# A change to a kernel

A Trainium2 kernel in raw Bass. Each change is traced through the code before it is run; then its result is given, and at the end why.

## The inputs

From the reference program:

~~~python
kernel_name = 'mk_early_fusion_d2_tok_img256_r4_ecc6dc'
~~~

The reference program's inputs, by name, type and shape:

~~~text
x: float32 [8, 1, 1024, 64]
txt: float32 [8, 32, 64]
L0_tok_d_gamma_batched: float32 [1024, 1024]
L0_tok_Wq: float32 [64, 64]
L0_tok_bq: float32 [64]
L0_tok_Wk: float32 [64, 64]
L0_tok_bk: float32 [64]
L0_tok_Wv: float32 [64, 64]
L0_tok_bv: float32 [64]
L0_tok_Wo: float32 [64, 64]
L0_tok_bo: float32 [64]
L0_tok_prelu_a: float32 []
L0_attn_qkv_w: float32 [64, 192]
L0_attn_qkv_b: float32 [192]
L0_attn_proj_w: float32 [64, 64]
L0_attn_proj_b: float32 [64]
L0_attn_rpb_table: float32 [127, 8]
L0_ffn_gate_w: float32 [64, 16]
L0_ffn_gate_b: float32 [16]
L0_ffn_w1: float32 [16, 64, 128]
L0_ffn_b1: float32 [16, 128]
L0_ffn_w2: float32 [16, 128, 64]
L0_ffn_b2: float32 [16, 64]
L0_ffn_gamma: float32 [64]
L0_ffn_beta: float32 [64]
L1_attn_Wq: float32 [64, 64]
L1_attn_Wkv: float32 [128, 64]
L1_attn_Wproj: float32 [64, 64]
L1_attn_bproj: float32 [64]
L1_ffn_ln1_w: float32 [64]
L1_ffn_ln2_w: float32 [64]
L1_ffn_wq: float32 [64, 64]
L1_ffn_wk: float32 [32, 64]
L1_ffn_wv: float32 [32, 64]
L1_ffn_wo: float32 [64, 64]
L1_ffn_router_w: float32 [8, 64]
L1_ffn_w1: float32 [8, 170, 64]
L1_ffn_w2: float32 [8, 64, 170]
L1_ffn_w3: float32 [8, 170, 64]
~~~

## The kernel

This version passes the check below. Parts that the changes do not touch are left out, as marked.

~~~python
from contextlib import ExitStack
import numpy as np
import concourse.bass as bass
from concourse import mybir
F32 = mybir.dt.float32
BF16 = mybir.dt.bfloat16
U32 = mybir.dt.uint32
ALU = mybir.AluOpType
ACT = mybir.ActivationFunctionType
AX = mybir.AxisListType
P = 128
B = 8
TX = 1024
TT = 32
N = TX + TT
C = 64
NT = 9
FULL = 8
NPAD = NT * P
BANK = 512
# ... lines 21 to 24 left out
class Names:
    def __init__(self, nc, ctx, const, stage):
        self.nc, self.ctx, self.const, self.stage = nc, ctx, const, stage
        self.side = ("left", "right")[const["building"] % 2]
    def sb(self, name, shape, dt=F32):
        return self.ctx.enter_context(self.nc.sbuf_tensor(f"{self.stage}_{name}", shape, dt, side=self.side))
    def sems(self, *names):
        held, made = self.const["held"][self.const["building"]]
        new = [held.enter_context(self.nc.semaphore(f"{self.stage}_{n}")) for n in names]
        made.extend(new)
        return new
    def pool_dma(self, const, n):
        return [const["ctx"].enter_context(self.nc.semaphore(f"{self.stage}_pool_dma{i}")) for i in range(n)]
# ... lines 38 to 92 left out
    parts = const["early"].get((no + 1, who), {})
    if slot in parts:
# ... lines 95 to 106 left out
def apart(eng, const):
    eng.sem_inc(const["passed"], 1)
def build_constants(pool, const):
    zeroed, made = const["zeroed"], const["made"]
    pool.memset(const["eye"][:, :], 0.0).then_inc(zeroed, 1)
    pool.memset(const["eye16"][:, :], 0.0).then_inc(zeroed, 1)
    pool.wait_ge(zeroed, 2)
# ... lines 114 to 116 left out
def at_least(eng, sem, value):
    if not isinstance(value, int) or value > 0:
        eng.wait_ge(sem, value)
def by_two(eng, step):
    step(0, 0, True, False)
    for it in range(0, (B - 2) // 2):
        for u in range(2):
            step(it * 2 + (1 + u), (1 + u) % 2, False, False)
    step(B - 1, (B - 1) % 2, False, True)
# ... lines 126 to 131 left out
def arrived(eng, sems, b, par, n=1):
    eng.wait_ge(sems[par], (b // 2 + 1) * 16 * n if isinstance(b, int) else (b - par) * 8 * n + 16 * n)
def token_mix(nc, a, const, ps, h_out):
    nt = FULL
# ... lines 136 to 138 left out
    place = {"activate": 1, "y_turn": 2, "x_turn": 3, "qk": 5, "v": 9, "rest": 7, "stack": 10}
    ACC, SIDE = (2, 3), (5, 6, 7)
    QK_BANK, V_BANK = (7, 5, 6, 7), 5
    with ExitStack() as ctx:
        nm = Names(nc, ctx, const, "mix")
        gam = nm.sb("gam", [P, nt, TX])
        gamT = nm.sb("gamT", [P, nt, TX])
# ... lines 146 to 154 left out
        x = nm.sb("x", [P, 2, nt, C])
        xrest = nm.sb("xrest", [P, nt, C])
        xs = nm.sb("xs", [P, nt, 4, C], BF16)
        x1 = nm.sb("x1", [P, TX], BF16)
        x2 = nm.sb("x2", [P, TX], BF16)
        hi2 = nm.sb("hi2", [P, 2, BANK], BF16)
        rest2 = nm.sb("rest2", [P, 4, BANK])
        mid2 = nm.sb("mid2", [P, 2, BANK], BF16)
        q1 = nm.sb("q1", [P, 2, TX], BF16)
        q2 = nm.sb("q2", [P, 2, TX], BF16)
        kA = nm.sb("kA", [P, 2, TX], BF16)
# ... lines 166 to 176 stand in the diff
                 "yt_mm", "res_made", "stored", "txt_out")
        S = dict(zip(names, nm.sems(*names)))
        x_in = nm.sems("x_in0", "x_in1")
        gam_in = nm.sems("gam_in0", "gam_in1")
        GT = (*range(0, NS, 2), *range(1, NS, 2))
        block = const["block"]
        h_img = h_out.rearrange("(b n) c -> b n c", n=N)
        def beside(b, par, first, last, n, end_parts, front_parts):
            for at, part in end_parts:
                if at == n and not first:
                    part(b - 1, 1 - par)
# ... lines 188 to 204 left out
        def _(sp):
            enter(sp, const, "sp")
            def load(b, par):
                sp.dma_start(x[:, par, :, :], a["x"][bass.ds(b, 1), 0].rearrange("b (t p) c -> p (b t) c", p=P))\
                    .then_inc(x_in[par], 16)
            load(0, 0)
            for i in range(nt):
                sp.dma_start(gam[:, i, :], a["L0_tok_d_gamma_batched"][i * P:(i + 1) * P, :]).then_inc(gam_in[i // 4], 16)
# ... lines 213 to 217 left out
            sp.wait_ge(S["rest_made"], 1)
            load(2, 0)
            sp.dma_start(h_img[:, TX:N, :], a["txt"]).then_inc(S["txt_out"], 16)
            for it in range(0, (B - 4) // 2):
                for u in range(2):
                    b = it * 2 + u
                    store(b)
                    sp.wait_ge(S["rest_made"], b + 2)
                    load(b + 3, (u + 1) % 2)
            sp.wait_ge(S["rest_made"], B - 2)
# ... lines 228 to 233 left out
        def _(pool):
            enter(pool, const, "pool")
            def front(b, par):
                pool.wait_ge(S["hi_made"], b + 1)
                pool.tensor_tensor(xrest[:, :, :], x[:, par, :, :], xs[:, :, 0, :], ALU.subtract).then_inc(S["rest_made"], 1)
                pool.wait_ge(S["mid_made"], b + 1)
                pool.tensor_tensor(xs[:, :, 2, :], xrest[:, :, :], xs[:, :, 1, :], ALU.subtract).then_inc(S["low_made"], 1)
# ... lines 241 to 306 left out
            def step(b, par, first, last):
                for n in range(NS):
                    scores(b, par, n + 2, last)
                    if n % 2:
                        weigh(b, par, n // 2)
                    beside(b, par, first, last, n, end_parts, front_parts)
# ... lines 313 to 344 left out
        def _(act):
# ... lines 346 to 359 left out
            def front(b, par):
# ... lines 361 to 366 left out
                def mid(i):
                    act.wait_ge(S["qrest_made"], b * 4 + i + 1)
                    dst = mid2[:, i, :] if i < 2 else kB[:, par, (i % 2) * BANK:(i % 2 + 1) * BANK]
                    act.activation(dst, rest2[:, i, :], ACT.Identity).then_inc(S["qmid_made"], 1)
                for i in range(4):
                    act.wait_ge(S["qk_mm"], b * 4 + i + 1)
                    dst = hi2[:, i, :] if i < 2 else kA[:, par, (i % 2) * BANK:(i % 2 + 1) * BANK]
# ... lines 374 to 388 left out
            def step(b, par, first, last):
                if not first:
                    end(b - 1, 1 - par)
                    end_rows(b - 1, 1 - par)
                if not last:
                    front(b + 1, 1 - par)
                if b + 2 < B:
                    split(b + 2, par)
# ... lines 397 to 423 left out
        def _(dve):
            enter(dve, const, "dve")
            def rest(i):
                def part(b, par):
                    dve.wait_ge(S["qhi_made"], b * 4 + i + 1)
                    src = hi2[:, i, :] if i < 2 else kA[:, par, (i % 2) * BANK:(i % 2 + 1) * BANK]
# ... lines 430 to 447 left out
            def values(b, par):
                dve.wait_ge(S["v_mm"], b + 1)
                dve.tensor_tensor(v[:, par, :, :], ps[:, V_BANK, :].rearrange("p (t c) -> p t c", c=C),
                                  bv[:, :].unsqueeze(1).broadcast_to([P, nt, C]), ALU.add).then_inc(S["v_made"], 1)
            def activate(b, par):
                dve.wait_ge(S["y_cp"], b + 1)
                dve.tensor_scalar(neg[:, :], y[:, :], 0.0, slope[:, 0:1], ALU.min, ALU.mult).then_inc(S["neg_made"], 1)
                dve.wait_ge(S["neg_made"], b + 1)
                at_least(dve, S["yt_mm"], b)
                dve.scalar_tensor_tensor(yact[:, :], y[:, :], 0.0, neg[:, :], ALU.max, ALU.add).then_inc(S["y_act"], 1)
# ... lines 458 to 460 left out
            def step(b, par, first, last):
                for n in range(NS):
                    dve.wait_ge(S["s_mm"], b * NS + n + 1)
                    at_least(dve, S["pv_mm"], b * nt + n // 2 - 1)
                    dve.tensor_tensor(g[:, n % 4, :], ps[:, n % 2, :], gamT[:, n // 2, (n % 2) * BANK:(n % 2 + 1) * BANK],
                                      ALU.mult).then_inc(S["g_made"], 1)
                    beside(b, par, first, last, n, end_parts, front_parts)
# ... lines 468 to 470 left out
            dve.tensor_tensor(wr[:, :], wf[:, :], wA[:, :], ALU.subtract).then_inc(S["wr_made"], 1)
            dve.wait_ge(S["wb_made"], 1)
            dve.tensor_tensor(wC[C:P, :], wr[C:P, :], wB[C:P, :], ALU.subtract).then_inc(S["wc_made"], 1)
# ... lines 474 to 480 left out
            for i in range(4):
                rest(i)(0, 0)
# ... lines 483 to 492 left out
            by_two(dve, step)
# ... lines 494 to 497 left out
def ln_scale(dve, stats, var, rstd, sq, sems, k, n):
    var_made, root_made, rstd_made = sems
    dve.tensor_scalar(var[:, 0:n], stats[:, 0:n, 1], LN_EPS, None, ALU.add).then_inc(var_made, 1)
    dve.wait_ge(root_made, k + 1)
    dve.reciprocal(rstd[:, 0:n], sq[:, 0:n]).then_inc(rstd_made, 1)
def heads_prep(nc, a, const, ps, h_in, qt_d, kt_d, v_d, vt_d):
    H, D = 8, 8
    R = 64
    with ExitStack() as ctx:
        nm = Names(nc, ctx, const, "pre")
        h = nm.sb("h", [P, 2, NT, C])
        bst = nm.sb("bst", [P, NT, 6])
        stats = nm.sb("stats", [P, NT, 2])
# ... lines 511 to 524 stand in the diff
        t126r = nm.sb("t126r", [P, 2, H])
        (w_in, w_scaled, zeroed, ones_set, t_in, t_split, consts_set, st_made, agg_made, var_made, tail_set, half_set,
         rstd_made, xn_made, xt_mm, xt_cp, qkv_mm, hi_made, rest_made, qmid_made, kmid_made, low_made, qt_mm, qt_cp, kt_cp,
         tail_cp, vt_made, q_out, k_out, vt_out) = nm.sems(
            "w_in", "w_scaled", "zeroed", "ones_set", "t_in", "t_split", "consts_set", "st_made", "agg_made",
            "var_made", "tail_set", "half_set", "rstd_made", "xn_made", "xt_mm", "xt_cp", "qkv_mm", "hi_made", "rest_made",
# ... lines 531 to 536 stand in the diff
        def tiles(m):
            return 2 if m < NB - 1 else 1
        def parts(x, m, slot0, n, step=1):
            t = x[:, 2 * m:2 * m + tiles(m), :].rearrange("p t (h r) -> p (t h) r", r=R)
            t = t[:, :, (1 + slot0) * D:7 * D].rearrange("p a (s d) -> p a s d", d=D)
            return t[:, :, 0:(n - 1) * step + 1:step, :]
        arrived_rows = const["ready_of"][const["building"] - 1]
        def ready(sp, b):
            for x in (q_out, k_out, vt_out):
                sp.wait_ge(x, 16 * (b + 1))
            sp.wait_ge(v_out[b % 2], 16 * (b // 2 + 1))
        const["ready_of"][const["building"]] = ready
        def load(sp, b, par):
            arrived_rows(sp, b)
            src = h_b[bass.ds(b, 1), :, :]
            sp.dma_start(h[:, par, 0:FULL, :], src[:, 0:TX, :].rearrange("b (t p) c -> p (b t) c", p=P)).then_inc(h_in_s[par], 16)
            for r in (0, TT):
                sp.dma_start(h[r:r + TT, par, FULL, :], src[:, TX:N, :].rearrange("b n c -> (b n) c")).then_inc(h_in_s[par], 16)
        def measure(dve, b, par):
            arrived(dve, h_in_s, b, par, 3)
            for t in range(NT):
                st = dve.bn_stats(bst[:, t, :], h[:, par, t, :])
            st.then_inc(st_made, 1)
            dve.wait_ge(st_made, b + 1)
            apart(dve, const)
            for t in range(NT):
                st = dve.bn_aggr(stats[:, t, :], bst[:, t, :])
            st.then_inc(agg_made, 1)
            dve.wait_ge(agg_made, b + 1)
            dve.tensor_scalar(var[:, :], stats[:, :, 1], LN_EPS, None, ALU.add).then_inc(var_made, 1)
# ... lines 567 to 575 stand in the diff
            sp.dma_start(w[0:C, :], a["L0_attn_qkv_w"]).then_inc(w_in, 16)
            sp.dma_start(w[C:C + 1, :], a["L0_attn_qkv_b"].rearrange("(o c) -> o c", o=1)).then_inc(w_in, 16)
            sp.dma_start(t126[:, :], a["L0_attn_rpb_table"][126:127, :].broadcast_to([P, H])).then_inc(t_in, 16)
            load(sp, 1, 1)
        const["early"][const["building"], "dve"] = {1: lambda dve: measure(dve, 0, 0), 2: lambda dve: norm(dve, 0, 0)}
        yield fetch
        @block.sync
# ... lines 583 to 668 stand in the diff
                    if c >= 3:
                        if c % 2:
                            pe.wait_ge(qt_cp, b * 4 + (c - 3) // 2 + 1)
# ... lines 672 to 719 stand in the diff
                                        ps[s * TT:(s + 1) * TT, 3 + NB - 1, 2 * C:3 * C]
                                        .rearrange("p (h d) -> p h d", d=D)[:, s:H:2, :], ACT.Identity)
# ... lines 722 to 803 stand in the diff
    stage = "cau"
    U = 4
    PPB = kt_d.shape[1]
    pairs = B * PPB
    RM = 96
    MR = 8
    D = 16
    DV = D + 1
    RING, MRING, QT = 4, 3, 3
    groups = []
    for t in range(3):
# ... lines 815 to 821 left out
    group_of = [n for n, (_, g) in enumerate(groups) for _ in g]
    third_last = [max(n for n, (t, _) in enumerate(groups) if t == x) for x in range(3)]
    maxes = []
    for j in range(FULL):
        n = -(-(j + 1) * P // BANK)
# ... lines 827 to 830 left out
    side = ([("max", 1, m) for m in range(AHEAD, NM)] + [("max", 2, m) for m in range(BETWEEN)]
            + [("turn", 1, w) for w in range(QT)] + [("max", 2, m) for m in range(BETWEEN, AHEAD)])
    assert len(side) % MRING == 0
    cut = [len(side) * c // NU for c in range(NU + 1)]
    with ExitStack() as ctx:
        nm = Names(nc, ctx, const, stage)
        qT = nm.sb("qT", [P, U, 2, N], BF16)
        kT = nm.sb("kT", [P, U, N], BF16)
# ... lines 839 to 848 left out
        (set_up, mpart_set, ms_set, mask_set, s_mm, p_made, pv_mm, o_cp, mx_mm, mx_red, m_row, m_hi, m_r1, m_mid, c_made,
         t_mm, t_cp) = nm.sems(
# ... lines 851 to 853 left out
        loads = nm.sems("load0", "load1", "load2", "load3")
# ... lines 855 to 870 left out
        def load(sp, it, u):
            bi, pp = pair_of(it, u)
            if pp == 0:
                arrived_heads(sp, (it * U + u) // PPB)
            for dst, src in ((qT[:, u, :, :], qt_d[bi, pp].rearrange("b w p n -> p (b w) n")),
                             (kT[:, u, :], kt_d[bi, pp].rearrange("b p n -> (b p) n")),
                             (v[:, u, :, :, :], v_d[bi, pp].rearrange("b p (t s d) -> (b p) t s d", t=NT, s=2)),
                             (vt[:, u, :, :], vt_d[bi].rearrange("b p (h d) -> (b p) h d", d=32)[:, 2 * pp:2 * pp + 2, :])):
                sp.dma_start(dst, src).then_inc(loads[u], 16)
# ... lines 880 to 895 left out
        def _(pool):
# ... lines 897 to 905 left out
            def step(it):
                for u in range(U):
                    pool.wait_ge(o_cp, (it * U + u + 1) * 3)
                    for g in range(4):
                        s, par = g // 2, g % 2
                        bi, pp = pair_of(it, u)
                        r = (2 * pp + s) * DV
                        dst = o_d[bi, par, r:r + DV, :].rearrange("b p n -> (b p) n")
                        pool.dma_start(dst, o[32 * g:32 * g + DV, u % 2, :]).then_inc(stored[u % 2], 16)
# ... lines 915 to 917 left out
        def _(pe):
# ... lines 919 to 948 left out
            def turn(w, slot):
                bank = ps[:, 4 + slot, :].bitcast(BF16)
                if w == QT - 1:
                    mm = pe.transpose(bank[:, 0:2 * TT], ms[0:2 * TT, FULL, 0:P], eye[0:2 * TT, 0:2 * TT])
                else:
                    for t in range(FULL):
                        mm = pe.transpose(bank[:, t * P:(t + 1) * P], ms[:, t, w * P:(w + 1) * P], eye[:, :])
                mm.then_inc(t_mm, 1)
            def side_step(it, u, pos, last):
# ... lines 958 to 960 left out
                k, slot = it * U + u, (u + ahead) % U
# ... lines 962 to 1106 left out
            def step(it, last):
                for u in range(U - 1 if last else U):
                    make(it * U + u + 1, (u + 1) % U)
# ... lines 1110 to 1112 left out
def attend_heads(nc, a, const, ps, qt_d, kt_d, v_d, vt_d, o_d, corner):
# ... lines 1114 to 1117 left out
    D = 8
    DV = D + 1
# ... lines 1120 to 1135 left out
    with ExitStack() as ctx:
        nm = Names(nc, ctx, const, stage)
        qT = nm.sb("qT", [P, U, N], BF16)
        mz = nm.sb("mz", [P, 2, NT, P], BF16)
        kT = nm.sb("kT", [P, U, N], BF16)
# ... lines 1141 to 1225 left out
        def _(pool):
# ... lines 1227 to 1231 left out
            def step(it):
                for u in range(U):
                    pool.wait_ge(o_cp, (it * U + u + 1) * 3)
                    for g in range(4):
                        s, par = g // 2, g % 2
                        r = (2 * u + s) * DV
                        dst = o_d[bass.ds(it, 1), par, r:r + DV, :].rearrange("b p n -> (b p) n")
                        pool.dma_start(dst, o[32 * g:32 * g + DV, u % 2, :]).then_inc(stored[u % 2], 16)
# ... lines 1240 to 1242 left out
        def _(pe):
# ... lines 1244 to 1276 left out
            def turn(w, u, pos):
# ... lines 1278 to 1285 left out
            def side_step(it, u, pos, last):
# ... lines 1287 to 1289 left out
                k, slot = it * U + u, (u + ahead) % U
# ... lines 1291 to 1442 left out
            def step(it, last):
                for u in range(U - 1 if last else U):
                    make(it * U + u + 1)
# ... lines 1446 to 1449 left out
def project(nc, a, const, ps, stage, heads, D, o_d, w_in_d, bias_d, res_d, h_out, least=None):
    NO = o_d.shape[1]
    DV = D + 1
    HR = heads * DV
    OB, RB = 3, 4
    with ExitStack() as ctx:
        nm = Names(nc, ctx, const, stage)
# ... lines 1457 to 1464 left out
        res = nm.sb("res", [P, RB, NT, C])
# ... lines 1466 to 1479 left out
        parts = ((0, C), (C, HR))
        arrived_heads = const["ready_of"][const["building"] - 1]
        def load(eng, b):
            arrived_heads(eng, b)
            at_least(eng, S["sum_made" if NO == 2 else "ot_mm"], b - OB + 1)
            for r0, r1 in parts:
                eng.dma_start(o[r0:r1, b % OB, :, :], o_d[bass.ds(b, 1), :, r0:r1, :].rearrange("b e r n -> r (b e) n"))\
                    .then_inc(o_in[b % OB], 16)
# ... lines 1488 to 1557 left out
        def _(pe):
            enter(pe, const, "pe")
            def front(b, par):
# ... lines 1561 to 1565 left out
                for t in range(NT):
                    src = osum[:, par, t * P:t * P + rows(t)] if NO == 2 else o[:, b % OB, 0, t * P:t * P + rows(t)]
# ... lines 1568 to 1570 left out
            def turn(b, par):
# ... lines 1572 to 1665 left out
def moe(nc, a, const, ps, stage, relu, E, h_in, outer, h_out, gate_w, gate_b, norm_w, w1_d, b1_d, w3_d, w2_d, b2_d,
# ... lines 1667 to 1683 left out
    with ExitStack() as ctx:
        nm = Names(nc, ctx, const, stage)
# ... lines 1686 to 1699 left out
        stats = nm.sb("stats", [P, MT, 2])
        var = nm.sb("var", [P, MT])
        half = nm.sb("half", [P, MT])
        rstd = nm.sb("rstd", [P, MT])
        cen = nm.sb("cen", [P, MT, C])
        xn = nm.sb("xn", [P, 2, MT, C])
# ... lines 1706 to 1734 left out
        res = nm.sb("res", [P, MT, C])
# ... lines 1736 to 1744 left out
        WB, SIDE, ACC = 4, 6, 7
# ... lines 1746 to 1772 left out
        def load(sp, k, par):
            arrived_rows(sp, ((k + 1) * MN - 1) // N)
            for s in range(2):
                sp.dma_start(tiles_of(h[:, par, :, :], s), rows_of(h_in, k, s)).then_inc(h_sem[par], 16)
# ... lines 1777 to 1801 left out
        def norm(dve, j, par):
# ... lines 1803 to 1806 left out
                dve.tensor_tensor(xn[:, par, :, :], cen[:, :, :], scale, ALU.mult).then_inc(S["xn_made"], 1)
            else:
                dve.tensor_tensor(cen[:, :, :], h[:, par, :, :], scale, ALU.mult).then_inc(S["cen_made"], 1)
# ... lines 1810 to 1875 left out
        def _(pool):
# ... lines 1877 to 1888 left out
            def root(j, par):
                pool.wait_ge(S["var_made"], j + 1)
                pool.tensor_tensor(rstd[:, :], var[:, :], half[:, :], ALU.pow).then_inc(S["rstd_made"], 1)
# ... lines 1892 to 1907 left out
            def step(k, par, first, last):
                for n in range(NH):
                    beside(k, par, first, last, n, end_parts, route_parts)
                    if last and n == 7:
                        early(pool, const, "pool", 1)
# ... lines 1913 to 2069 left out
        def _(dve):
            enter(dve, const, "dve")
            def top_(j, par):
                made(dve, j, "lg_mm")
                got = ps[:, SIDE, 0:MT * E].rearrange("p (t e) -> p t e", e=E)
# ... lines 2075 to 2174 left out
            def step(k, par, first, last):
                for n in range(NH):
                    m, r = hr(n), (par * NH + n) % RING
                    src, bank = act1, WB
                    dve.wait_ge(S["act_made"], k * NH + n + 1)
                    dve.wait_ge(S["wb_mm"], k * NH + n + 1)
                    if not relu:
# ... lines 2182 to 2185 left out
                        src, bank = sw, 2
# ... lines 2187 to 2214 left out
def expert_units(nc, a, const, ps, stage, h_in, outer, h_out, gate_w, norm_w, w1_d, w3_d, w2_d, sel_d):
    E, EP, E3 = 8, 4, 24
    UN = 3 * EP
# ... lines 2218 to 2234 left out
    with ExitStack() as ctx:
        nm = Names(nc, ctx, const, stage)
# ... lines 2237 to 2248 left out
        rstd = nm.sb("rstd", [P, MT])
        cen = nm.sb("cen", [P, MT, C])
        xn = nm.sb("xn", [P, 2, MT, C])
# ... lines 2252 to 2274 left out
        res = nm.sb("res", [P, MT, C])
# ... lines 2276 to 2288 left out
        def at(step, offset):
            j, rest = divmod(step - offset, UN)
# ... lines 2291 to 2304 left out
        def load(sp, j, par):
            arrived_rows(sp, (j * 2 * EN + 2 * en(j) - 1) // N)
            for s in range(2):
                sp.dma_start(tiles_of(h[:, par, :, :], j, s), rows_of(h_in, j, s)).then_inc(h_sem[par], 16)
        def stats(dve, j):
# ... lines 2310 to 2351 left out
        def _(pool):
# ... lines 2353 to 2360 left out
            def norm(j):
# ... lines 2362 to 2393 left out
        def _(pe):
# ... lines 2395 to 2429 left out
            def first(n):
# ... lines 2431 to 2602 left out
def linear_attn(nc, a, const, ps, h_in, o_d):
    H, D = 8, 8
    DV = D + 1
    with ExitStack() as ctx:
        nm = Names(nc, ctx, const, "lin")
        h = nm.sb("h", [P, 2, NT, C])
        bst = nm.sb("bst", [P, NT, 6])
        stats = nm.sb("stats", [P, NT, 2])
        var = nm.sb("var", [P, NT])
        half = nm.sb("half", [P, NT])
        rstd = nm.sb("rstd", [P, NT])
        xn = nm.sb("xn", [P, NT, C])
# ... lines 2615 to 2640 left out
        def load(sp, b, par):
            arrived_rows(sp, b)
            bi = bass.ds(b, 1)
            sp.dma_start(h[:, par, 0:FULL, :], h_b[bi, 0:TX, :].rearrange("b (t p) c -> p (b t) c", p=P)).then_inc(h_sem[par], 16)
            sp.dma_start(h[0:TT, par, FULL, :], h_b[bi, TX:N, :].rearrange("b n c -> (b n) c")).then_inc(h_sem[par], 16)
        def made(dve, k, name):
            dve.wait_ge(S[name], k + 1)
        def measure(dve, b, par):
# ... lines 2649 to 2659 left out
        def norm(dve, b, par):
            made(dve, b, "rstd_made")
            at_least(dve, S["xt_mm"], b * 3)
            for t in range(NT):
                dve.tensor_scalar(xn[:, t, :], h[:, par, t, :], stats[:, t, 0:1], rstd[:, t:t + 1], ALU.subtract,
                                  ALU.mult).then_inc(S["xn_made"], 1)
        def root(pool, b):
            pool.wait_ge(S["var_made"], b + 1)
            pool.tensor_tensor(rstd[:, :], var[:, :], half[:, :], ALU.pow).then_inc(S["rstd_made"], 1)
            pool.wait_ge(S["rstd_made"], b + 1)
# ... lines 2670 to 2690 left out
            def step(b, par, more):
                if more:
                    sp.wait_ge(S["xn_made"], (b + 1) * NT)
                    load(sp, b + 2, par)
# ... lines 2695 to 2711 left out
            def turn(b):
                for t in range(NT):
                    pe.wait_ge(S["xn_made"], b * NT + t + 1)
                    apart(pe, const)
                    mm = pe.transpose(ps[0:C, 3 + t // 4, (t % 4) * P:(t % 4) * P + rows(t)], xn[0:rows(t), t, :],
                                      const["eye"][0:rows(t), 0:rows(t)])
                    if t % 4 == 3 or t == NT - 1:
                        mm.then_inc(S["xt_mm"], 1)
# ... lines 2720 to 2751 left out
            def copy_turned(b):
                at_least(act, S["q_mm"], b * 3)
                for c in range(3):
                    n = min(4 * P, N - 4 * c * P)
                    act.wait_ge(S["xt_mm"], b * 3 + c + 1)
                    act.activation(xT[:, 4 * c * P:4 * c * P + n], ps[0:C, 3 + c, 0:n], ACT.Identity)\
                        .then_inc(S["xt_cp"], 1)
# ... lines 2759 to 2814 left out
def causal_prep(nc, a, const, ps, h_in, u_d, qt_d, kt_d, v_d, vt_d):
    HQ, HK, D = 4, 2, 16
    HR = HQ + HK
    with ExitStack() as ctx:
        nm = Names(nc, ctx, const, "cpr")
        h = nm.sb("h", [P, 2, NT, C])
        bst = nm.sb("bst", [P, NT, 6])
        stats = nm.sb("stats", [P, NT, 2])
# ... lines 2823 to 2825 left out
        rstd = nm.sb("rstd", [P, 2, NT])
# ... lines 2827 to 2829 left out
        xn = nm.sb("xn", [P, NT, C])
        nw = nm.sb("nw", [C, 1])
        cen = nm.sb("cen", [P, NT, C])
# ... lines 2833 to 2842 left out
        qs = nm.sb("qs", [P, NT, HQ, P], BF16)
        ks = nm.sb("ks", [P, NT, HK, P], BF16)
        qT = nm.sb("qT", [P, 2, HQ, N], BF16)
        kT = nm.sb("kT", [P, 2, HK, N], BF16)
# ... lines 2847 to 2860 left out
        XT, QKV, TURN = 0, 2, 5
# ... lines 2862 to 2869 left out
        def slots(x, slot0, n, step=1):
# ... lines 2871 to 2878 left out
        def load(sp, b, par):
            arrived_rows(sp, b)
            bi = bass.ds(b, 1)
            sp.dma_start(h[:, par, 0:FULL, :], h_b[bi, 0:TX, :].rearrange("b (t p) c -> p (b t) c", p=P)).then_inc(h_sem[par], 16)
            for r in (0, TT):
                sp.dma_start(h[r:r + TT, par, FULL, :], h_b[bi, TX:N, :].rearrange("b n c -> (b n) c")).then_inc(h_sem[par], 16)
# ... lines 2885 to 3030 left out
            def root(b):
                act.wait_ge(S["var_made"], b + 1)
                act.activation(sq[:, 0, :], var[:, 0, :], ACT.Sqrt).then_inc(S["root_made"], 1)
# ... lines 3034 to 3208 left out
    tiles = -(-hidden // P)
# ... lines 3210 to 3217 left out
    rest = np.zeros((rows_, experts_, C), np.float32)
# ... lines 3219 to 3258 left out
def program(nc, a, out):
    with ExitStack() as ctx:
        ps = ctx.enter_context(nc.psum_tensor("ps", [P, 8, BANK], F32))
        const = {
            "eye": ctx.enter_context(nc.sbuf_tensor("eye", [P, P], F32)),
            "eye16": ctx.enter_context(nc.sbuf_tensor("eye16", [P, P], BF16)),
            "ctx": ctx,
            "passed": ctx.enter_context(nc.semaphore("passed")),
            "tidied": ctx.enter_context(nc.semaphore("tidied")),
            "zeroed": ctx.enter_context(nc.semaphore("cst_zeroed")),
            "made": ctx.enter_context(nc.semaphore("cst_made")),
# ... lines 3270 to 3275 left out
        qt_d = dram("qt_d", [B, 4, P, N], BF16)
        kt_d = dram("kt_d", [B, 4, P, N], BF16)
# ... lines 3278 to 3336 left out
~~~

## The check

Each version is built for the chip and then run in the instruction-level simulator with its race detector on. The run must end, and the outputs must be finite and agree with the reference within bounds. A version can fail by a data race, a semaphore race, a deadlock, NaN or inf, wrong values, a read of memory that it has not written, or a refusal by the build. The simulator fills memory that was never written with NaN and refuses most reads of bytes that still belong to an earlier tile.

## Change 1, to the kernel above

~~~diff
--- before.py
+++ after.py
@@ -166,11 +166,9 @@
         kB = nm.sb("kB", [P, 2, TX], BF16)
         kC = nm.sb("kC", [P, 2, TX], BF16)
         v = nm.sb("v", [P, 2, nt, C])
-        g = nm.sb("g", [P, 4, BANK])
-        y = nm.sb("y", [P, BANK])
-        neg = nm.sb("neg", [P, BANK])
-        yact = nm.sb("yact", [P, BANK])
-        res = nm.sb("res", [P, nt, C])
+        g = gam[:, 0:2, :].rearrange("p a (b n) -> p (a b) n", b=2)
+        y, neg = gam[:, 2, 0:BANK], gam[:, 2, BANK:2 * BANK]
+        yact, res = gam[:, 3, 0:BANK], gam[:, 3, BANK:2 * BANK].rearrange("p (t c) -> p t c", c=C)
         names = ("w_in", "gt_mm", "gt_cp", "gt_cp_act", "wv_mm", "wv_cp", "wa_made", "wr_made", "wb_made", "wc_made",
                  "hi_made", "rest_made", "mid_made", "low_made", "xt_mm", "xt_cp", "qk_mm", "qhi_made", "qrest_made",
                  "qmid_made", "stacks_made", "v_mm", "v_made", "s_mm", "g_made", "pv_mm", "y_cp", "neg_made", "y_act",
@@ -511,14 +509,15 @@
         var = nm.sb("var", [P, NT])
         half = nm.sb("half", [P, NT])
         rstd = nm.sb("rstd", [P, NT])
+        cen = nm.sb("cen", [P, NT, C])
         xn = nm.sb("xn", [P, NT, C])
         xT = nm.sb("xT", [C + 1, NPAD])
         w = nm.sb("w", [C + 1, 3 * C])
-        qs = nm.sb("qs", [P, NT, H * R], BF16)
-        ks = nm.sb("ks", [P, NT, H * R], BF16)
+        qs, ks = ([x[:, i, :, :] for i in range(2)] for x in (nm.sb("qs", [P, 2, NT, H * R], BF16),
+                                                              nm.sb("ks", [P, 2, NT, H * R], BF16)))
         rest = nm.sb("rest", [P, 5, 2, 2 * C])
         qT = nm.sb("qT", [P, 4, N], BF16)
-        kT = nm.sb("kT", [P, 4, N], BF16)
+        kT = nm.sb("kT", [P, 2, 4, N], BF16)
         v = nm.sb("v", [P, 2, H // 2, NT, 2, D + 1])
         vt = nm.sb("vt", [64, H, D + 1])
         t126 = nm.sb("t126", [P, H])
@@ -531,6 +530,7 @@
             "qmid_made", "kmid_made", "low_made", "qt_mm", "qt_cp", "kt_cp", "tail_cp", "vt_made", "q_out", "k_out", "vt_out")
         h_in_s = nm.sems("h_in0", "h_in1")
         v_out = nm.sems("v_out0", "v_out1")
+        (cen_made,) = nm.sems("cen_made")
         block = const["block"]
         h_b = h_in.rearrange("(b n) c -> b n c", n=N)
         NB = 5
@@ -567,9 +567,11 @@
         def norm(dve, b, par):
             dve.wait_ge(rstd_made, b + 1)
             at_least(dve, xt_mm, b * 3)
-            for t in range(NT):
-                dve.tensor_scalar(xn[:, t, :], h[:, par, t, :], stats[:, t, 0:1], rstd[:, t:t + 1], ALU.subtract,
-                                  ALU.mult).then_inc(xn_made, 1)
+            dve.tensor_tensor(cen[:, :, :], h[:, par, :, :], stats[:, :, 0:1].broadcast_to([P, NT, C]), ALU.subtract)\
+                .then_inc(cen_made, 1)
+            dve.wait_ge(cen_made, b + 1)
+            dve.tensor_tensor(xn[:, :, :], cen[:, :, :], rstd[:, :].unsqueeze(2).broadcast_to([P, NT, C]), ALU.mult)\
+                .then_inc(xn_made, 1)
         def fetch(sp):
             sp.wait_ge(tail_set, 1)
             load(sp, 0, 0)
@@ -583,86 +585,93 @@
         def _(sp):
             enter(sp, const, "sp")
             first_loads(sp, const)
-            sp.wait_ge(xn_made, NT)
-            load(sp, 2, 0)
-            def step(b, par):
-                if b == 3:
+            for b in range(2):
+                sp.wait_ge(cen_made, b + 1)
+                load(sp, b + 2, b)
+            def store_turned(b, par):
+                sp.wait_ge(qt_cp, b * 4 + 4)
+                apart(sp, const)
+                sp.wait_ge(tail_cp, b * 2 + 2)
+                sp.dma_start(qt_d[bass.ds(b, 1)].rearrange("b u p n -> p (b u) n"), qT[:, :, :]).then_inc(q_out, 16)
+                sp.wait_ge(kt_cp, b * 4 + 4)
+                sp.dma_start(kt_d[bass.ds(b, 1)].rearrange("b u p n -> p (b u) n"), kT[:, par, :, :]).then_inc(k_out, 16)
+            for b in range(B):
+                par = b % 2
+                if b == 4:
                     ahead(sp, const)
-                if b + 3 < B:
-                    sp.wait_ge(xn_made, (b + 2) * NT)
-                    load(sp, b + 3, 1 - par)
+                if b > 0:
+                    store_turned(b - 1, 1 - par)
                 sp.wait_ge(hi_made, (b + 1) * NB)
                 sp.wait_ge(vt_made, b + 1)
                 sp.dma_start(v_d[bass.ds(b, 1)].rearrange("b p n -> (b p) n"),
                              v[:, par, :, :, :, :].rearrange("p u t s d -> p (u t s d)")).then_inc(v_out[par], 16)
                 sp.dma_start(vt_d[bass.ds(b, 1)].rearrange("b p n -> p (b n)"), vt[:, :, :].rearrange("p h d -> p (h d)")).then_inc(vt_out, 16)
-                sp.wait_ge(qt_cp, b * 4 + 4)
-                apart(sp, const)
-                sp.wait_ge(tail_cp, b * 2 + 2)
-                sp.dma_start(qt_d[bass.ds(b, 1)].rearrange("b u p n -> p (b u) n"), qT[:, :, :]).then_inc(q_out, 16)
-                sp.wait_ge(kt_cp, b * 4 + 4)
-                sp.dma_start(kt_d[bass.ds(b, 1)].rearrange("b u p n -> p (b u) n"), kT[:, :, :]).then_inc(k_out, 16)
-            for b in range(B):
-                step(b, b % 2)
+                if b + 4 < B:
+                    sp.wait_ge(cen_made, b + 3)
+                    load(sp, b + 4, par)
+            store_turned(B - 1, (B - 1) % 2)
         @block.gpsimd
         def _(pool):
             enter(pool, const, "pool")
             pool.memset(h[:, :, FULL, :], 0.0).then_inc(tail_set, 1)
             pool.memset(half[:, :], -0.5).then_inc(half_set, 1)
-            pool.memset(qs[:, :, :], 0.0).then_inc(zeroed, 1)
-            pool.memset(ks[:, :, :], 0.0).then_inc(zeroed, 1)
+            for x in (*qs, *ks):
+                pool.memset(x, 0.0).then_inc(zeroed, 1)
             pool.wait_ge(half_set, 1)
             def root(b):
                 pool.wait_ge(var_made, b + 1)
                 pool.tensor_tensor(rstd[:, :], var[:, :], half[:, :], ALU.pow).then_inc(rstd_made, 1)
                 pool.wait_ge(rstd_made, b + 1)
+            pool.memset(v[:, :, :, :, :, D:D + 1].rearrange("p b u t s o -> p (b u t s) o"), 1.0).then_inc(ones_set, 1)
+            pool.wait_ge(zeroed, 6)
+            for i in range(2):
+                pool.memset(ks[i].rearrange("p t (h r) -> p t h r", r=R)[:, :, :, 0:3], 1.0).then_inc(ones_set, 1)
+                pool.memset(qs[i].rearrange("p t (h r) -> p t h r", r=R)[:, :, :, 3:6], 1.0).then_inc(ones_set, 1)
+            pool.wait_ge(ones_set, 7)
             root(0)
-            pool.wait_ge(zeroed, 4)
-            pool.memset(v[:, :, :, :, :, D:D + 1].rearrange("p b u t s o -> p (b u t s) o"), 1.0).then_inc(ones_set, 1)
-            qh = qs[:, :, :].rearrange("p t (h r) -> p t h r", r=R)
-            kh = ks[:, :, :].rearrange("p t (h r) -> p t h r", r=R)
-            pool.memset(kh[:, :, :, 0:3], 1.0).then_inc(ones_set, 1)
-            pool.memset(qh[:, :, :, 3:6], 1.0).then_inc(ones_set, 1)
-            pool.wait_ge(ones_set, 5)
             tidy(pool, const)
             root(1)
             for b in range(0, B):
+                if b == 0:
+                    root(2)
                 for m in range(NB):
                     n = tiles(m)
                     pool.wait_ge(rest_made, b * 2 * NB + 2 * m + 1)
                     apart(pool, const)
                     src = rest[:, m, 0, 0:n * C].rearrange("p (a d) -> p a d", d=D)
-                    pool.tensor_copy(parts(qs, m, 3, 2), src.unsqueeze(2).broadcast_to([P, n * H, 2, D]))\
+                    pool.tensor_copy(parts(qs[b % 2], m, 3, 2), src.unsqueeze(2).broadcast_to([P, n * H, 2, D]))\
                         .then_inc(qmid_made, 1)
-                if b + 2 < B:
-                    root(b + 2)
                 pool.wait_ge(qmid_made, (b + 1) * NB)
+                if b + 3 < B:
+                    root(b + 3)
         @block.tensor
         def _(pe):
             enter(pe, const, "pe")
-            pe.wait_ge(zeroed, 4)
+            pe.wait_ge(zeroed, 6)
             pe.wait_ge(w_in, 32)
             pe.wait_ge(w_scaled, 1)
-            pe.wait_ge(consts_set, 3)
+            pe.wait_ge(consts_set, 6)
             def turn(b):
-                at_least(pe, tail_cp, b * 2 - 2)
-                at_least(pe, kt_cp, b * 4 - 4)
+                at_least(pe, tail_cp, (b - 1) * 2)
+                at_least(pe, qt_cp, (b - 1) * 4)
+                at_least(pe, kt_cp, (b - 1) * 4)
+                pe.wait_ge(xn_made, b + 1)
                 for c in range(3):
                     for t in range(4 * c, min(4 * c + 4, NT)):
-                        pe.wait_ge(xn_made, b * NT + t + 1)
-                        apart(pe, const)
                         mm = pe.transpose(ps[0:C, c, (t % 4) * P:(t % 4 + 1) * P], xn[:, t, :], const["eye"][:, :])
                     mm.then_inc(xt_mm, 1)
-            def step(b, par, first, last):
+            def heads(b):
                 for m in range(NB):
                     pe.wait_ge(xt_cp, b * 3 + m // 2 + 1)
+                    at_least(pe, rest_made, (b - 1) * 2 * NB + 2 * m + 2 if b else 0)
+                    if m == NB - 1:
+                        at_least(pe, vt_made, b)
                     for t in range(2 * m, 2 * m + tiles(m)):
                         mm = pe.matmul(ps[:, 3 + m, (t % 2) * 3 * C:(t % 2 + 1) * 3 * C], xT[:, t * P:(t + 1) * P],
                                        w[:, :], start=True, stop=True)
                     mm.then_inc(qkv_mm, 1)
-                if not last:
-                    turn(b + 1)
-                    pe.wait_ge(xt_cp, b * 3 + 6)
+            def stacks(b, par):
+                at_least(pe, xt_cp, min(b + 3, B) * 3)
                 pe.wait_ge(low_made, (b + 1) * 2 * NB)
                 bank = [ps[:, i, :].bitcast(BF16) for i in range(3)]
                 for c in range(9):
@@ -672,48 +681,62 @@
                         else:
                             pe.wait_ge(kt_cp, b * 4 + (c - 3) // 2 + 1)
                     if c < 8:
-                        src, u = (ks if c % 2 else qs), c // 2
+                        src, u = (ks[par] if c % 2 else qs[par]), c // 2
                         for t in range(FULL):
                             mm = pe.transpose(bank[c % 3][:, t * P:(t + 1) * P], src[:, t, u * P:(u + 1) * P],
                                               const["eye16"][:, :])
                     else:
                         apart(pe, const)
-                        for s, src in enumerate((qs, ks)):
+                        for s, src in enumerate((qs[par], ks[par])):
                             for u in range(4):
                                 o = (4 * s + u) * TT
                                 mm = pe.transpose(bank[c % 3][:, o:o + TT], src[0:TT, FULL, u * P:(u + 1) * P],
                                                   const["eye16"][0:TT, 0:TT])
                     mm.then_inc(qt_mm, 1)
             turn(0)
-            by_two(pe, step)
+            heads(0)
+            turn(1)
+            for b in range(B):
+                if b + 1 < B:
+                    heads(b + 1)
+                if b + 2 < B:
+                    turn(b + 2)
+                stacks(b, b % 2)
         @block.scalar
         def _(act):
             enter(act, const, "act")
-            act.wait_ge(ones_set, 5)
+            act.wait_ge(ones_set, 7)
             def copy_turned(b, chunks=range(3)):
                 at_least(act, qkv_mm, b * NB)
                 for c in chunks:
                     n = min(4, NT - 4 * c) * P
                     act.wait_ge(xt_mm, b * 3 + c + 1)
                     act.activation(xT[0:C, 4 * c * P:4 * c * P + n], ps[0:C, c, 0:n], ACT.Identity).then_inc(xt_cp, 1)
-            def step(b, par, first, last):
-                at_least(act, qt_mm, b * 9)
-                if not first:
-                    at_least(act, v_out[par], b // 2 * 16)
+            def high(b, par, m):
+                n = tiles(m)
+                act.wait_ge(qkv_mm, b * NB + m + 1)
+                for j in range(n):
+                    for s, (x, slot0, step) in enumerate(((qs[par], 0, 1), (ks[par], 1, 2))):
+                        src = ps[:, 3 + m, j * 3 * C + s * C:j * 3 * C + (s + 1) * C].rearrange("p (h d) -> p h d", d=D)
+                        dst = parts(x, m, slot0, 3, step)[:, j * H:(j + 1) * H, :, :]
+                        act.activation(dst, src.unsqueeze(2).broadcast_to([P, H, 3, D]), ACT.Identity)
+                src = ps[:, 3 + m, 0:n * 3 * C].rearrange("p (t c) -> p t c", c=3 * C)[:, :, 2 * C:3 * C]\
+                    .rearrange("p t (u s d) -> p t u s d", s=2, d=D)
+                for s in range(2):
+                    mm = act.activation(v[:, par, :, 2 * m:2 * m + n, s, 0:D].rearrange("p u t d -> p t u d"),
+                                        src[:, :, :, s, :], ACT.Identity)
+                mm.then_inc(hi_made, 1)
+            def copy_keys(b, par, u):
+                at_least(act, k_out, (b - 1) * 16)
+                act.wait_ge(qt_mm, b * 9 + 2 * u + 2)
+                act.activation(kT[:, par, u, 0:TX], ps[:, (2 * u + 1) % 3, :].bitcast(BF16), ACT.Identity).then_inc(kt_cp, 1)
+            def step(b, par):
+                at_least(act, qt_mm, (b - 1) * 9)
+                at_least(act, v_out[par], b // 2 * 16)
                 for m in range(NB):
-                    n = tiles(m)
-                    act.wait_ge(qkv_mm, b * NB + m + 1)
-                    for j in range(n):
-                        for s, (x, slot0, step) in enumerate(((qs, 0, 1), (ks, 1, 2))):
-                            src = ps[:, 3 + m, j * 3 * C + s * C:j * 3 * C + (s + 1) * C].rearrange("p (h d) -> p h d", d=D)
-                            dst = parts(x, m, slot0, 3, step)[:, j * H:(j + 1) * H, :, :]
-                            act.activation(dst, src.unsqueeze(2).broadcast_to([P, H, 3, D]), ACT.Identity)
-                    src = ps[:, 3 + m, 0:n * 3 * C].rearrange("p (t c) -> p t c", c=3 * C)[:, :, 2 * C:3 * C]\
-                        .rearrange("p t (u s d) -> p t u s d", s=2, d=D)
-                    for s in range(2):
-                        mm = act.activation(v[:, par, :, 2 * m:2 * m + n, s, 0:D].rearrange("p u t d -> p t u d"),
-                                            src[:, :, :, s, :], ACT.Identity)
-                    mm.then_inc(hi_made, 1)
+                    high(b, par, m)
+                    if b > 0 and m < 4:
+                        copy_keys(b - 1, 1 - par, m)
                 act.wait_ge(vt_out, b * 16)
                 for s in range(2):
                     mm = act.activation(vt[s * TT:(s + 1) * TT, s:H:2, 0:D],
@@ -722,82 +745,95 @@
                 mm.then_inc(vt_made, 1)
                 for m in range(NB):
                     n = tiles(m)
-                    if not last and 1 <= m < 4:
-                        copy_turned(b + 1, (m - 1,))
                     act.wait_ge(rest_made, b * 2 * NB + 2 * m + 2)
                     src = rest[:, m, 1, 0:n * C].rearrange("p (a d) -> p a d", d=D)
-                    act.activation(parts(ks, m, 2, 2, 2), src.unsqueeze(2).broadcast_to([P, n * H, 2, D]), ACT.Identity)\
+                    act.activation(parts(ks[par], m, 2, 2, 2), src.unsqueeze(2).broadcast_to([P, n * H, 2, D]), ACT.Identity)\
                         .then_inc(kmid_made, 1)
-                act.wait_ge(k_out, b * 16)
-                for u in range(4):
-                    act.wait_ge(qt_mm, b * 9 + 2 * u + 2)
-                    act.activation(kT[:, u, 0:TX], ps[:, (2 * u + 1) % 3, :].bitcast(BF16), ACT.Identity).then_inc(kt_cp, 1)
+                if b + 2 < B:
+                    copy_turned(b + 2)
             copy_turned(0)
-            by_two(act, step)
+            copy_turned(1)
+            for b in range(B):
+                step(b, b % 2)
+            for u in range(4):
+                copy_keys(B - 1, (B - 1) % 2, u)
         @block.vector
         def _(dve):
             enter(dve, const, "dve")
             not_early(dve, const, "dve")
             dve.memset(vt[:, :, :], 0.0).then_inc(zeroed, 1)
             dve.memset(xT[C:C + 1, :], 1.0).then_inc(zeroed, 1)
-            dve.wait_ge(zeroed, 4)
+            dve.wait_ge(zeroed, 6)
             for s in range(2):
                 dve.memset(vt[s * TT:(s + 1) * TT, s:H:2, D:D + 1], 1.0).then_inc(ones_set, 1)
             dve.wait_ge(w_in, 32)
             dve.tensor_scalar(w[:, 0:C], w[:, 0:C], float(D) ** -0.5, None, ALU.mult).then_inc(w_scaled, 1)
             dve.wait_ge(t_in, 16)
-            dve.wait_ge(ones_set, 5)
-            kh = ks[:, :, :].rearrange("p t (h r) -> p t h r", r=R)
+            dve.wait_ge(ones_set, 7)
+            kh = [x.rearrange("p t (h r) -> p t h r", r=R) for x in ks]
             src = t126[:, :]
             for i in range(3):
-                dve.tensor_copy(kh[:, :, :, 3 + i:4 + i], src.unsqueeze(1).unsqueeze(3).broadcast_to([P, NT, H, 1]))\
-                    .then_inc(consts_set, 1)
-                dve.wait_ge(consts_set, i + 1)
+                for x in kh:
+                    dve.tensor_copy(x[:, :, :, 3 + i:4 + i], src.unsqueeze(1).unsqueeze(3).broadcast_to([P, NT, H, 1]))\
+                        .then_inc(consts_set, 1)
+                dve.wait_ge(consts_set, 2 * i + 2)
                 if i < 2:
-                    dve.tensor_tensor(t126r[:, i, :], src, kh[:, 0, :, 3 + i], ALU.subtract).then_inc(t_split, 1)
+                    dve.tensor_tensor(t126r[:, i, :], src, kh[0][:, 0, :, 3 + i], ALU.subtract).then_inc(t_split, 1)
                     dve.wait_ge(t_split, i + 1)
                     src = t126r[:, i, :]
             def low(b, m):
                 n = tiles(m)
-                for s, (x, got, slot, has) in enumerate(((qs, 5, 5, 3), (ks, 0, 0, 2))):
+                for s, (x, got, slot, has) in enumerate(((qs[b % 2], 5, 5, 3), (ks[b % 2], 0, 0, 2))):
                     dve.wait_ge((qmid_made, kmid_made)[s], b * NB + m + 1)
                     dve.tensor_tensor(parts(x, m, slot, 1)[:, :, 0, :],
                                       rest[:, m, s, 0:n * C].rearrange("p (a d) -> p a d", d=D),
                                       parts(x, m, has, 1)[:, :, 0, :], ALU.subtract).then_inc(low_made, 1)
-            def step(b, par, first, last):
+            def difference(b, par, m):
+                n = tiles(m)
+                dve.wait_ge(hi_made, b * NB + m + 1)
+                if m == NB - 1:
+                    dve.wait_ge(vt_made, b + 1)
+                for s, (x, has) in enumerate(((qs[par], 0), (ks[par], 1))):
+                    at_least(dve, low_made, (b - 1) * 2 * NB + 2 * m + s + 1)
+                    got = ps[:, 3 + m, 0:n * 3 * C].rearrange("p (t c) -> p t c", c=3 * C)[:, :, s * C:(s + 1) * C]
+                    dve.tensor_tensor(rest[:, m, s, 0:n * C].rearrange("p (t h d) -> p t h d", t=n, d=D),
+                                      got.rearrange("p t (h d) -> p t h d", d=D),
+                                      parts(x, m, has, 1)[:, :, 0, :].rearrange("p (t h) d -> p t h d", t=n),
+                                      ALU.subtract).then_inc(rest_made, 1)
+            def copy_queries(b, u):
+                dve.wait_ge(q_out, b * 16)
+                dve.wait_ge(qt_mm, b * 9 + 2 * u + 1)
+                dve.tensor_copy(qT[:, u, 0:TX], ps[:, (2 * u) % 3, :].bitcast(BF16)).then_inc(qt_cp, 1)
+            def copy_last(b, par):
+                dve.wait_ge(qt_mm, b * 9 + 9)
+                at_least(dve, k_out, (b - 1) * 16)
+                for s, x in enumerate((qT, kT[:, par, :, :])):
+                    dve.tensor_copy(x[:, :, TX:N], ps[:, 2, :].bitcast(BF16)[:, s * 4 * TT:(s + 1) * 4 * TT]
+                                    .rearrange("p (u n) -> p u n", u=4)).then_inc(tail_cp, 1)
+            def step(b, par):
+                for m in range(NB):
+                    if b > 0 and m < 4:
+                        copy_queries(b - 1, m)
+                    if b > 0 and m == 4:
+                        copy_last(b - 1, 1 - par)
+                    difference(b, par, m)
+                if b == 0:
+                    measure(dve, 2, 0)
                 if b + 2 < B:
-                    measure(dve, b + 2, par)
-                for m in range(NB):
-                    n = tiles(m)
-                    dve.wait_ge(hi_made, b * NB + m + 1)
-                    if m == NB - 1:
-                        dve.wait_ge(vt_made, b + 1)
-                    for s, (x, has) in enumerate(((qs, 0), (ks, 1))):
-                        at_least(dve, low_made, (b - 1) * 2 * NB + 2 * m + s + 1)
-                        got = ps[:, 3 + m, 0:n * 3 * C].rearrange("p (t c) -> p t c", c=3 * C)[:, :, s * C:(s + 1) * C]
-                        dve.tensor_tensor(rest[:, m, s, 0:n * C].rearrange("p (t h d) -> p t h d", t=n, d=D),
-                                          got.rearrange("p t (h d) -> p t h d", d=D),
-                                          parts(x, m, has, 1)[:, :, 0, :].rearrange("p (t h) d -> p t h d", t=n),
-                                          ALU.subtract).then_inc(rest_made, 1)
+                    norm(dve, b + 2, par)
                 for m in range(NB):
                     low(b, m)
-                dve.wait_ge(q_out, b * 16)
-                for u in range(4):
-                    dve.wait_ge(qt_mm, b * 9 + 2 * u + 1)
-                    dve.tensor_copy(qT[:, u, 0:TX], ps[:, (2 * u) % 3, :].bitcast(BF16)).then_inc(qt_cp, 1)
-                    if u == 3 and b + 2 < B:
-                        norm(dve, b + 2, par)
-                dve.wait_ge(qt_mm, b * 9 + 9)
-                dve.wait_ge(k_out, b * 16)
-                for s, x in enumerate((qT, kT)):
-                    dve.tensor_copy(x[:, :, TX:N], ps[:, 2, :].bitcast(BF16)[:, s * 4 * TT:(s + 1) * 4 * TT]
-                                    .rearrange("p (u n) -> p u n", u=4)).then_inc(tail_cp, 1)
+                if b + 3 < B:
+                    measure(dve, b + 3, 1 - par)
                 if b in (4, 5, 6):
                     early(dve, const, "dve", b - 3)
             measure(dve, 1, 1)
             norm(dve, 1, 1)
             for b in range(B):
-                step(b, b % 2, b == 0, b == B - 1)
+                step(b, b % 2)
+            for u in range(4):
+                copy_queries(B - 1, u)
+            copy_last(B - 1, (B - 1) % 2)
         yield ready
 MASKED = -1e30
 def attend_causal(nc, a, const, ps, qt_d, kt_d, v_d, vt_d, o_d):
~~~

### Trace

1. Hunks in order.
 - Mix: `g`, `y`, `neg`, `yact`, `res` become views of `gam` tiles 0 to 3.
 - Pre buffers: new `cen`; `qs` and `ks` become two slots each; `kT` gains a slot.
 - Pre: new semaphore `cen_made`.
 - `norm`: nine `tensor_scalar` become two `tensor_tensor`; `xn_made` counts 1 per batch instead of 9.
 - sync: loads wait on `cen_made`; q/k stores move one batch later.
 - gpsimd: four slot memsets, `zeroed` target 6, `ones_set` target 7, `root(0)` moved, later roots shifted.
 - tensor: `turn`, `heads`, `stacks` pipelined; banks 0 to 2 and 3 to 7.
 - scalar: `high`, `copy_keys`, `copy_turned(b + 2)`.
 - vector: `consts_set` reaches 6; `difference`, `copy_queries`, `copy_last`; `norm` and `measure` moved.

2. Mix aliases. `g` covers `gam[:, 0:2, :]`: 2 x 1024 floats seen as 4 x 512, the old shape. `y` and `neg` share tile 2; `yact` and `res` share tile 3. The five views are disjoint. Can `g[:, 0, :]` be written while a transpose still reads `gam`? The write follows `dve.wait_ge(S["s_mm"], b * NS + n + 1)`, and the Trainium skill states that matmuls complete in program order, so any transpose issued before that score is finished. The PE lines that place the transposes are left out, so this rests on unseen order. `GT` lists the even entries first, consistent with tiles 0 to 3 being freed first. No fault is shown here.

3. Space. Mix drops 8192 + 3 x 2048 + 2048 = 16384 bytes per partition. Pre gains 2304 for `cen`, 2 x 9216 for `qs` and `ks`, and 8448 for `kT`: 29184. Eight lines of mix declarations are left out, so the total of the two neighbouring stages cannot be formed.

4. `norm` shapes. `stats[:, :, 0:1].broadcast_to([P, NT, C])` and `rstd[:, :].unsqueeze(2)` both give [128, 9, 64], matching `h[:, par, :, :]`, `cen` and `xn`. All lie in SBUF and start at partition 0, which is legal for VectorE. `dve.wait_ge(cen_made, b + 1)` orders the second instruction after the first. The counts are consistent: sync waits for `cen_made` b+1 before overwriting `h`, and the PE waits for `xn_made` b+1.

5. Startup on gpsimd. The new order is:
 - `tail_set` and `half_set` memsets, then four memsets with `zeroed`, so gpsimd contributes 4.
 - `pool.wait_ge(half_set, 1)`, then the `v` memset with `ones_set` (1).
 - `pool.wait_ge(zeroed, 6)`.
 - Four slot memsets, so gpsimd's share of `ones_set` is 5, then `pool.wait_ge(ones_set, 7)`.
 - Only then `root(0)`, whose `pool.tensor_tensor(rstd ... ALU.pow).then_inc(rstd_made, 1)` is the first increment of `rstd_made`.
 In the old code `root(0)` stood in front of `pool.wait_ge(zeroed, 4)`. The missing two `zeroed` increments must come from another engine.

6. Who supplies them? In the pre stage the other increments are `dve.memset(vt[:, :, :], 0.0).then_inc(zeroed, 1)` and `dve.memset(xT[C:C + 1, :], 1.0).then_inc(zeroed, 1)`. Likewise `ones_set` needs the two `vt` column memsets on vector. `zeroed` here is the local name from `nm.sems`, separate from `const["zeroed"]`. The pre stage is printed whole, and no other line increments it.

7. Where do those memsets stand in vector's stream? They follow `enter(dve, const, "dve")` and `not_early(dve, const, "dve")`. The batch 0 statistics are registered by `const["early"][const["building"], "dve"] = {1: lambda dve: measure(dve, 0, 0), 2: lambda dve: norm(dve, 0, 0)}`. The body of pre's vector block calls only `measure(dve, 1, 1)`, `norm(dve, 1, 1)` and later batches itself. So `norm(dve, 0, 0)` is issued either inside mix's vector program, through `early`, or at the `not_early` call. The helper bodies are left out. Both of those positions precede the `vt` and `xT` memsets on the same queue.

8. Does `norm(dve, 0, 0)` block there? Its first line is `dve.wait_ge(rstd_made, b + 1)`, that is `rstd_made >= 1`. Its only producer is `root`. With `zeroed` at 4, gpsimd sits at `pool.wait_ge(zeroed, 6)` and never reaches `root(0)`. Vector sits at `rstd_made >= 1` and never reaches the memsets. The Trainium skill says the VectorE queue is strict FIFO, so the memsets cannot pass the wait. Could something outside raise either semaphore? `early` and `not_early` run the registered parts; the printed parts increment `st_made`, `agg_made`, `var_made`, `cen_made` and `xn_made`, and `passed` through `apart`, none of which is `zeroed`. The cycle is closed: vector waits for gpsimd's root, and gpsimd waits for vector's memsets.

9. Could a still later issue of batch 0's `norm` avoid it? `norm(dve, 1, 1)` waits for `rstd_made >= 2` and writes the same `xn` after `at_least(dve, xt_mm, 3)`, which needs `turn(0)`, which waits for `xn_made >= 1` from batch 0. Issuing batch 0 after batch 1 would therefore block as well, and no printed place in the pre vector block after the memsets issues it.

10. Remaining places, tensor. `turn(b)` writes banks 0 to 2 after `tail_cp` and the `qt_cp` and `kt_cp` counts of batch b-1. At b=2 in the loop's first trip, `turn(2)` wants `tail_cp >= 2` and `qt_cp >= 4`, but `stacks(0)`, which feeds those copies, is issued after `turn(2)` in the same trip. Is that another stall? `at_least(pe, tail_cp, (b - 1) * 2)` with b=2 is 2, and `copy_last(0, 0)` sits in vector's step 1 and waits for `qt_mm >= 9`, which only `stacks(0)` produces.

11. That count needs care. `turn(2)` is called at trip b=0, before `stacks(0, 0)`. Its argument is 2, so the wait values are 2, 4 and 4. Stacks completed before it number 0, so `tail_cp` is 0 unless another producer exists; `copy_last` is the only one. By these lines the PE would stop here too, even if startup succeeded. For `turn(1)` the values are 0, so those three waits vanish. This is a second circular wait, later than the first.

12. Scalar. `step(b)` waits for `qt_mm >= (b - 1) * 9`; at b=2 that is 9, the stacks of batch 0, the right owner of slot 0 in `qs` and `ks`. `kT[:, par]` waits for `k_out` of two batches before. The buffer choices agree, so this closes.

13. Weighing. The startup cycle of steps 5 to 8 holds on every schedule and comes as soon as vector reaches the batch 0 `norm`. The cycle of steps 10 and 11 is also unconditional, but lies behind it. The `gam` aliases and the space total rest on unseen lines and show no fault. The expected failure is a deadlock, with gpsimd at `zeroed >= 6` and vector at `rstd_made >= 1`.

Verdict before the run: it deadlocks (chance of passing: 3 in 100).

### Result

The version deadlocked.

~~~text
DeadlockException: Deadlock detected!
simulate(): machine quiescent with 11 timeline(s) still parked — deadlock:
  Core 0: DVE waits for PL, PL waits for DVE.
  Core 0: DVE is stuck at I-2463 (TensorTensor, kernel.py:570): pre_rstd_made (Sem158) is 0 and must be >= 1. PL I-2615 (TensorTensor, kernel.py:623) would add 1, but comes 5 instructions after I-2609, where PL is stuck; 7 more instructions would add to it.
  Core 0: PL is stuck at I-2609 (Memset, kernel.py:628): pre_zeroed (Sem148) is 4 and must be >= 6. DVE I-4205 (Memset, kernel.py:764) would add 1, but comes 4 instructions after I-2463, where DVE is stuck; 1 more instruction would add to it.
  Core 0: SP is stuck at I-2470 (EventSemaphore, just before kernel.py:552): pre_cen_made (Sem180) is 0 and must be >= 1. DVE I-2463 (TensorTensor, kernel.py:570) would add 1, but DVE is stuck at it; 7 more instructions would add to it.
  Core 0: PE is stuck at I-2773 (EventSemaphore, just before kernel.py:661): done_dve (Sem108) is 0 and must be >= 1. DVE I-4204 (Drain, jus
~~~

## Trying a fix

Steps 5 to 8 found it: DVE I-2463 needs pre_rstd_made >= 1, PL I-2609 pre_zeroed >= 6. Steps 10 and 11 found the hidden stall: `turn(b)` follows only `stacks(b - 3)`. Repairs: earlier `root(0)`, counts from `b - 2`; the two `kT` slots sharing `k_out` are now split.

~~~diff
--- before.py
+++ after.py
@@ -525,8 +525,9 @@
         (w_in, w_scaled, zeroed, ones_set, t_in, t_split, consts_set, st_made, agg_made, var_made, tail_set, half_set,
          rstd_made, xn_made, xt_mm, xt_cp, qkv_mm, hi_made, rest_made, qmid_made, kmid_made, low_made, qt_mm, qt_cp, kt_cp,
-         tail_cp, vt_made, q_out, k_out, vt_out) = nm.sems(
+         tail_cp, vt_made, q_out, vt_out) = nm.sems(
             "w_in", "w_scaled", "zeroed", "ones_set", "t_in", "t_split", "consts_set", "st_made", "agg_made",
             "var_made", "tail_set", "half_set", "rstd_made", "xn_made", "xt_mm", "xt_cp", "qkv_mm", "hi_made", "rest_made",
-            "qmid_made", "kmid_made", "low_made", "qt_mm", "qt_cp", "kt_cp", "tail_cp", "vt_made", "q_out", "k_out", "vt_out")
+            "qmid_made", "kmid_made", "low_made", "qt_mm", "qt_cp", "kt_cp", "tail_cp", "vt_made", "q_out", "vt_out")
+        k_out = nm.sems("k_out0", "k_out1")
         h_in_s = nm.sems("h_in0", "h_in1")
         v_out = nm.sems("v_out0", "v_out1")
@@ -543,7 +544,8 @@
         arrived_rows = const["ready_of"][const["building"] - 1]
         def ready(sp, b):
-            for x in (q_out, k_out, vt_out):
+            for x in (q_out, vt_out):
                 sp.wait_ge(x, 16 * (b + 1))
-            sp.wait_ge(v_out[b % 2], 16 * (b // 2 + 1))
+            for x in (k_out, v_out):
+                sp.wait_ge(x[b % 2], 16 * (b // 2 + 1))
         const["ready_of"][const["building"]] = ready
         def load(sp, b, par):
@@ -595,5 +597,5 @@
                 sp.dma_start(qt_d[bass.ds(b, 1)].rearrange("b u p n -> p (b u) n"), qT[:, :, :]).then_inc(q_out, 16)
                 sp.wait_ge(kt_cp, b * 4 + 4)
-                sp.dma_start(kt_d[bass.ds(b, 1)].rearrange("b u p n -> p (b u) n"), kT[:, par, :, :]).then_inc(k_out, 16)
+                sp.dma_start(kt_d[bass.ds(b, 1)].rearrange("b u p n -> p (b u) n"), kT[:, par, :, :]).then_inc(k_out[par], 16)
             for b in range(B):
                 par = b % 2
@@ -624,4 +626,5 @@
                 pool.wait_ge(rstd_made, b + 1)
             pool.memset(v[:, :, :, :, :, D:D + 1].rearrange("p b u t s o -> p (b u t s) o"), 1.0).then_inc(ones_set, 1)
+            root(0)
             pool.wait_ge(zeroed, 6)
             for i in range(2):
@@ -629,5 +632,4 @@
                 pool.memset(qs[i].rearrange("p t (h r) -> p t h r", r=R)[:, :, :, 3:6], 1.0).then_inc(ones_set, 1)
             pool.wait_ge(ones_set, 7)
-            root(0)
             tidy(pool, const)
             root(1)
@@ -653,7 +655,7 @@
             pe.wait_ge(consts_set, 6)
             def turn(b):
-                at_least(pe, tail_cp, (b - 1) * 2)
-                at_least(pe, qt_cp, (b - 1) * 4)
-                at_least(pe, kt_cp, (b - 1) * 4)
+                at_least(pe, tail_cp, (b - 2) * 2)
+                at_least(pe, qt_cp, (b - 2) * 4)
+                at_least(pe, kt_cp, (b - 2) * 4)
                 pe.wait_ge(xn_made, b + 1)
                 for c in range(3):
@@ -728,5 +730,5 @@
                 mm.then_inc(hi_made, 1)
             def copy_keys(b, par, u):
-                at_least(act, k_out, (b - 1) * 16)
+                at_least(act, k_out[par], b // 2 * 16)
                 act.wait_ge(qt_mm, b * 9 + 2 * u + 2)
                 act.activation(kT[:, par, u, 0:TX], ps[:, (2 * u + 1) % 3, :].bitcast(BF16), ACT.Identity).then_inc(kt_cp, 1)
@@ -807,5 +809,5 @@
             def copy_last(b, par):
                 dve.wait_ge(qt_mm, b * 9 + 9)
-                at_least(dve, k_out, (b - 1) * 16)
+                at_least(dve, k_out[par], b // 2 * 16)
                 for s, x in enumerate((qT, kT[:, par, :, :])):
                     dve.tensor_copy(x[:, :, TX:N], ps[:, 2, :].bitcast(BF16)[:, s * 4 * TT:(s + 1) * 4 * TT]
~~~

`root(0)` now needs only `half_set` and batch 0's variance, so both startup waits can end. `turn(2)` waits for no stack copies, and `turn(3)` only for batch 0's, already issued. With `k_out[par]`, each later key store of a slot is issued after that slot's wait for the earlier ones. One more semaphore is held. Left-out lines around `ahead` and `early`, and races hidden by the early stop, remain the risk. Chance of passing: 77 in 100.

The patched version passed the check.

The run confirms that the startup cycle is gone and that the whole program ends with correct values; the patched version was not run on a chip. The patch cures both cycles and gives up none of the pipelining. The `k_out` split was not tested alone. By the printed waits the key store of batch `b + 1` is issued with no wait for the end of batch `b`'s, so the split gives two key stores that may be in flight together separate counts.

## Why change 1 failed

The deciding rule is from the code: every increment that could free each wait stands behind the other wait. Before the change, `root(0)` stood ahead of `pool.wait_ge(zeroed, 4)`, which protected it. For `turn(b)` the rule is to count only copies whose `stacks` was issued earlier. The Trainium skill lists unsatisfiable semaphore waits as a cause of hangs, so a chip would hang as well (not run).

The trace in hindsight. Steps 5 to 8 decided it, and they hold. Step 3 miscounts: the mark leaves out lines 146 to 154, which are nine lines, not eight. Step 10 says "of batch b-1", but counts of `(b - 1) * 2` and `(b - 1) * 4` are reached when batch b-2 is done; its values for `turn(2)` are right. Step 12 did not mention that one `k_out` served two key stores that can be in flight together; the slots and counts agree. Step 7 rested on the left-out `early` and `not_early` bodies; the message settles that the batch 0 `norm` precedes the `vt` memset. Steps 2 and 3 leaned on left-out lines; the patched version keeps the `gam` views and the new buffers, and its run shows no fault there.

Steps 10 and 11 named a second cycle that the failing run stopped before. The patched version does not have it: with `(b - 2)` those waits are 0 for `turn(2)`. No run showed that cycle alone, so it rests on the printed order of `turn` and `stacks`.

To carry over. When a step such as `root(0)` is moved behind a semaphore wait, list which engine supplies each increment of that wait, and check that none of them stands behind work, including parts hoisted into an earlier stage, that needs the moved step.
